# A change to a kernel

A Trainium2 kernel in raw Bass. Each change is traced through the code before it is run; then its result is given, and at the end why.

## The inputs

From the reference program:

~~~python
kernel_name = 'mk_conv_preact_d1_conv_nchw128_r2_94fca1'
~~~

The reference program's inputs, by name, type and shape:

~~~text
x: float32 [4, 64, 128, 128]
L0_conv_w_qkv: float32 [192, 64]
L0_conv_b_qkv: float32 [192]
L0_conv_w_dw: float32 [192, 1, 3, 3]
L0_conv_b_dw: float32 [192]
L0_conv_temperature: float32 [4, 1, 1]
L0_conv_w_mlp: float32 [64, 64]
L0_conv_b_mlp: float32 [64]
L0_conv_w_proj: float32 [64, 64]
L0_conv_b_proj: float32 [64]
~~~

## The kernel

This version passes the check below.

~~~python
from contextlib import ExitStack
import numpy as np
import concourse.bass as bass
from concourse import mybir
ALU = mybir.AluOpType
ACT = mybir.ActivationFunctionType
F32 = mybir.dt.float32
F16 = mybir.dt.float16
AX_X = mybir.AxisListType.X
ABSMAX = bass.bass_isa.ReduceOp.absmax
B, C, H, W = 4, 64, 128, 128
HEADS, WS = 4, 8
HW = WS * WS
QKV = 3 * C
P = 2 * C
PAIRS = B // 2
TAPS = 9
EPS = 1e-5
GROUPS = 4
GW = WS
STRIP = GROUPS * GW
BAND = 2 * WS
STRIPS = W // STRIP
BANDS = H // BAND
STEPS = PAIRS * BANDS * STRIPS
PAIR_STEPS = BANDS * STRIPS
PW = W + 2
PIX = PW * (H + 2)
HR, HC = BAND + 2, STRIP + 2
NP = BAND * GW
PASSES = 14
NPIX = GROUPS * P
WINDOWS = 2 * GROUPS
CHUNKS = BANDS
STAT_ROWS = 512 // W
STATS = H // STAT_ROWS
WSCALE = 1024.0
XSCALE = 64.0
BIAS_ROWS = 32
NEG = -3.0e38
TINY = 1.0e-12
SCALED = 2 * QKV
BIASES = 4 * QKV
def wait(engine, semaphore, value):
    if isinstance(value, int) and value <= 0:
        return
    engine.wait_ge(semaphore, value)
SCALES_SET = 24
MEANS_SET = SCALES_SET + 2
def build(nc, x, w_dw_rows, w_qkv_scale, biases, weights, inside_c, out):
    with ExitStack() as ctx:
        def sb(name, shape, dt=F32):
            return ctx.enter_context(nc.sbuf_tensor(name, shape, dt))
        def psum(name):
            return ctx.enter_context(nc.psum_tensor(name, [P, 512], F32))
        def sem(name):
            return ctx.enter_context(nc.semaphore(name))
        X = sb("X", [P, PAIRS * PIX])
        Xv = X[:].rearrange("p (j r c) -> p j r c", j=PAIRS, c=PW)
        Xr = X[:].rearrange("p (r c) -> p r c", c=PW)
        T = sb("T", [P, HR, HC])
        high_n = sb("high_n", [P, HR, HC], F16)
        low_n = sb("low_n", [P, HR, HC], F16)
        full, part = [P, 2, 2, GROUPS, HR * GW], [P, 2, 2, GROUPS, NP]
        high01 = sb("high01", full, F16)
        high2low0 = sb("high2low0", full, F16)
        high2low1 = sb("high2low1", full, F16)
        low2rows = sb("low2rows", part, F16)
        low2inside = sb("low2inside", part, F16)
        conv_w = sb("conv_w", [P, PASSES, QKV], F16)
        score_scale = sb("score_scale", [P, 1])
        v_scale = sb("v_scale", [P, 1])
        qkv = sb("qkv", [P, 2, GROUPS, 3, 2, C])
        scores = sb("scores", [P, WINDOWS, C])
        probs = scores
        probs_t = sb("probs_t", [P, GROUPS, 2, C])
        v_t = sb("v_t", [P, NPIX])
        gate = sb("gate", [P, NPIX])
        mixed = sb("mixed", [P, BAND, STRIP])
        neg_max = sb("neg_max", [P, WINDOWS])
        total = sb("total", [P, WINDOWS])
        inv_total = sb("inv_total", [P, WINDOWS])
        staged = sb("staged", [P, 2, BAND, W])
        consts = sb("consts", [P, 4 * P + 2 * HW + 3])
        ident, group_mean, mlp, proj = (consts[:, n * P:(n + 1) * P] for n in range(4))
        b_mlp = consts[:, 4 * P:4 * P + HW]
        other_head = consts[:, 4 * P + HW:4 * P + 2 * HW]
        b_proj = consts[:, 4 * P + 2 * HW:4 * P + 2 * HW + 1]
        split = consts[:, 4 * P + 2 * HW + 1:4 * P + 2 * HW + 3]
        inside_rc = sb("inside_rc", [P, H + W], F16)
        in_rows, in_cols = inside_rc[:, 0:H], inside_rc[:, H:H + W]
        stats = sb("stats", [P, STATS, 6])
        mean_var = sb("mean_var", [P, 2])
        small = sb("small", [P, 8])
        norm = sb("norm", [P, 2])
        scratch = staged[:].rearrange("p a b c -> p (a b c)")
        w_dw_b = scratch[:, 0:TAPS * QKV]
        w_full = scratch[:, TAPS * QKV:2 * TAPS * QKV]
        w_t = scratch[:, 2 * TAPS * QKV:2 * TAPS * QKV + QKV]
        temper = scratch[:, 2 * TAPS * QKV + QKV:2 * TAPS * QKV + 2 * QKV]
        w_max = scratch[:, 2 * TAPS * QKV + 2 * QKV:2 * TAPS * QKV + 3 * QKV]
        by_tap = "p (t o) -> p t o"
        high_w = w_dw_b[:, 0:TAPS * QKV // 2].bitcast(F16)
        low_w = w_dw_b[:, TAPS * QKV // 2:TAPS * QKV].bitcast(F16)
        bias = slice(C, C + BIAS_ROWS)
        dw_max, chan = gate[:, 0:QKV], gate[:, QKV:2 * QKV]
        spare = qkv[:, 1].rearrange("p g k t c -> p (g k t c)")
        b_qkv_b, b_dw_b, bias_a, bias_d = (spare[:, n * QKV:(n + 1) * QKV] for n in range(4))
        bias_hi = spare[bias, 4 * QKV:4 * QKV + QKV // 2].bitcast(F16)
        inv_chan = v_t[:, 0:QKV]
        bias_lo, bias_hi_f = v_t[bias, QKV:2 * QKV], scores[bias, 0:3].rearrange("p w c -> p (w c)")
        diagonal = scores[:, 4, :]
        conv_ps = [psum("conv_ps0"), psum("conv_ps1")]
        scores_ps = psum("scores_ps")
        gate_ps = psum("gate_ps")
        v_t_ps = psum("v_t_ps")
        probs_t_ps = psum("probs_t_ps")
        mix_ps = psum("mix_ps")
        proj_ps = psum("proj_ps")
        x_in = [sem(f"x_in{n}") for n in range(CHUNKS)]
        x_in_next = sem("x_in_next")
        weights_in = sem("weights_in")
        consts_in = sem("consts_in")
        w_max_ready = sem("w_max_ready")
        w_tempered = sem("w_tempered")
        w_product = sem("w_product")
        w_scaled = sem("w_scaled")
        w_high_ready = sem("w_high_ready")
        conv_w_ready = sem("conv_w_ready")
        low_w_ready = sem("low_w_ready")
        borders_clear = sem("borders_clear")
        chan_ready = sem("chan_ready")
        biases_used = sem("biases_used")
        setup = sem("setup")
        group_mean_done = sem("group_mean_done")
        centred = sem("centred")
        group_var_done = sem("group_var_done")
        var_ready = sem("var_ready")
        dev_ready = sem("dev_ready")
        norm_chain = sem("norm_chain")
        norm_ready = sem("norm_ready")
        high_ready = sem("high_ready")
        low_ready = sem("low_ready")
        operands_ready = sem("operands_ready")
        inside_ready = sem("inside_ready")
        conv_done = sem("conv_done")
        qkv_ready = sem("qkv_ready")
        gate_done = sem("gate_done")
        v_t_done = sem("v_t_done")
        scores_done = sem("scores_done")
        max_ready = sem("max_ready")
        masked = sem("masked")
        shifted = sem("shifted")
        exp_ready = sem("exp_ready")
        total_ready = sem("total_ready")
        inv_ready = sem("inv_ready")
        probs_ready = sem("probs_ready")
        probs_t_done = sem("probs_t_done")
        probs_t_ready = sem("probs_t_ready")
        v_t_ready = sem("v_t_ready")
        gate_biased = sem("gate_biased")
        gate_ready = sem("gate_ready")
        mix_done = sem("mix_done")
        mixed_ready = sem("mixed_ready")
        proj_done = sem("proj_done")
        out_ready = sem("out_ready")
        staged_free = sem("staged_free")
        stored = staged_free
        def patch(s, r0, c0, rows, cols):
            row = ((s >> 2) & (PAIRS * BANDS - 1)) * BAND + ((s >> 5) & (PAIRS - 1)) * 2
            return Xr[:, bass.ds(row + r0, rows), bass.ds((s & 3) * STRIP + c0, cols)]
        block = ctx.enter_context(nc.Block())
        @block.sync
        def _(sp):
            halves = x.rearrange("(j b) c h w -> j (b c) h w", j=PAIRS)
            rows = H // CHUNKS
            for n in range(CHUNKS):
                sp.dma_start(Xv[:, 0, 1 + n * rows:1 + (n + 1) * rows, 1:1 + W],
                             halves[0, :, n * rows:(n + 1) * rows, :]).then_inc(x_in[n], 16)
            sp.wait_ge(consts_in, 16 * 2)
            for n in range(CHUNKS):
                sp.dma_start(Xv[:, 1, 1 + n * rows:1 + (n + 1) * rows, 1:1 + W],
                             halves[1, :, n * rows:(n + 1) * rows, :]).then_inc(x_in_next, 16)
            bands = out.rearrange("(j b) c h w -> j (b c) h w", j=PAIRS)
            for j in range(PAIRS):
                with sp.Fori(0, BANDS // 2) as i:
                    for k in range(2):
                        sp.wait_ge(out_ready, (i * 2 + (j * BANDS + k + 1)) * STRIPS)
                        sp.wait_ge(stored, (i * 2 + (j * BANDS + k + 2)) * 16)
                        sp.dma_start(bands[j, :, bass.ds((i * 2 + k) * BAND, BAND), :],
                                     staged[:, k]).then_inc(stored, 16)
            sp.wait_ge(stored, 16 * (2 + PAIRS * BANDS))
        @block.gpsimd
        def _(pool):
            nc.gpsimd.memset(Xv[:, :, 0:H + 2:H + 1, :], 0.0)
            nc.gpsimd.memset(Xv[:, :, 1:H + 1, 0:PW:PW - 1], 0.0).then_inc(borders_clear, 1)
            nc.gpsimd.memset(small[:, 6:7], 0.0).then_inc(staged_free, 32)
            pool.wait_ge(weights_in, 16 * 3)
            nc.gpsimd.tensor_tensor(w_t, w_t, temper, ALU.mult).then_inc(w_tempered, 1)
            pool.wait_ge(w_tempered, 1)
            nc.gpsimd.partition_all_reduce(w_max, w_t, P, ABSMAX).then_inc(w_max_ready, 1)
            over = [P, TAPS, QKV]
            wf = w_full.rearrange(by_tap, t=TAPS)
            nc.gpsimd.tensor_tensor(wf, w_dw_b.rearrange(by_tap, t=TAPS), w_t.unsqueeze(1).to_broadcast(over),
                                    ALU.mult).then_inc(w_product, 1)
            pool.wait_ge(w_product, 1)
            pool.wait_ge(chan_ready, 1)
            nc.gpsimd.tensor_tensor(wf, wf, inv_chan.unsqueeze(1).to_broadcast(over), ALU.mult).then_inc(w_scaled, 1)
            pool.wait_ge(biases_used, 1)
            pool.wait_ge(w_scaled, 1)
            pool.wait_ge(consts_in, 16 * 2)
            def inside(s, k):
                wait(pool, conv_done, (s - 1) * GROUPS)
                r = in_rows[bias, bass.ds(((s >> 2) & (BANDS - 1)) * BAND, BAND)]
                c = in_cols[bias, bass.ds((s & (STRIPS - 1)) * STRIP, STRIP)].rearrange("p (g c) -> p g c", c=GW)
                over = [BIAS_ROWS, GROUPS, BAND, GW]
                for t in range(2):
                    last = nc.gpsimd.tensor_tensor(
                        low2inside[bias, k, t].rearrange("p g (r c) -> p g r c", c=GW),
                        r.unsqueeze(1).unsqueeze(3).to_broadcast(over), c.unsqueeze(2).to_broadcast(over), ALU.mult)
                last.then_inc(inside_ready, 1)
            inside(0, 0)
            inside(1, 1)
            with pool.Fori(1, STEPS // 2) as i:
                for k in range(2):
                    inside(i * 2 + k, k)
        @block.scalar
        def _(act):
            act.dma_start(scratch[:, 2 * TAPS * QKV:2 * TAPS * QKV + SCALED], w_qkv_scale).then_inc(weights_in, 16)
            act.dma_start(w_dw_b, w_dw_rows).then_inc(weights_in, 16)
            act.dma_start(spare[:, 0:BIASES], biases).then_inc(weights_in, 16)
            act.dma_start(consts[:], weights).then_inc(consts_in, 16)
            act.dma_start(inside_rc[:], inside_c).then_inc(consts_in, 16)
            def conv_weights():
                act.wait_ge(w_scaled, 1)
                act.wait_ge(chan_ready, 1)
                nc.scalar.activation(high_w, w_full, ACT.Copy).then_inc(w_high_ready, 1)
                act.wait_ge(w_high_ready, 1)
                hw, lw = (w.rearrange("p (y x o) -> p y x o", y=3, x=3) for w in (high_w, low_w))
                up, down = slice(0, C), slice(C, P)
                for first, half, of, col in ((0, up, hw, 0), (0, down, hw, 1), (6, up, hw, 2), (6, down, hw, 0),
                                             (9, down, hw, 1), (3, up, lw, 0), (3, down, lw, 1), (9, up, lw, 2)):
                    if of is lw:
                        act.wait_ge(low_w_ready, 1)
                    nc.scalar.activation(conv_w[half, first:first + 3, :], of[half, :, col, :], ACT.Copy)
                nc.scalar.activation(conv_w[up, 12, :], hw[up, 0, 2, :], ACT.Copy)
                nc.scalar.activation(conv_w[down, 12, :], hw[down, 1, 2, :], ACT.Copy)
                nc.scalar.activation(conv_w[up, 13, :], hw[up, 2, 2, :], ACT.Copy).then_inc(conv_w_ready, 1)
            def deviation(n):
                act.wait_ge(var_ready, n)
                nc.scalar.activation(small[:, 3:4], small[:, 2:3], ACT.Sqrt).then_inc(dev_ready, 1)
            def high(s):
                act.wait_ge(norm_ready, s + 1)
                wait(act, operands_ready, s)
                nc.scalar.activation(high_n[:], T[:], ACT.Copy).then_inc(high_ready, 1)
            def evacuate(s, k, g):
                act.wait_ge(conv_done, s * GROUPS + (g + 1))
                wait(act, v_t_done, s - 1)
                nc.scalar.activation(qkv[:, k, g].rearrange("p k t c -> p t k c"),
                                     conv_ps[g % 2][:, 0:2 * QKV].rearrange("p (t k c) -> p t k c", t=2, k=3),
                                     ACT.Copy).then_inc(qkv_ready, 1)
            def v_up(s):
                act.wait_ge(v_t_done, s)
                wait(act, mix_done, s - 1)
                nc.scalar.activation(v_t[:], v_t_ps[:], ACT.Identity, scale=v_scale[:, 0:1]).then_inc(v_t_ready, 1)
            def exponent(s):
                act.wait_ge(shifted, s)
                nc.scalar.activation(probs[:], scores[:], ACT.Exp, scale=score_scale[:, 0:1]).then_inc(exp_ready, 1)
            def gelu(s):
                act.wait_ge(gate_biased, s)
                nc.scalar.activation(gate[:], gate[:], ACT.Gelu).then_inc(gate_ready, 1)
                nc.scalar.activation(small[:, 7:8], small[:, 6:7], ACT.Exp)
            def probs_up(s):
                act.wait_ge(probs_t_done, s)
                wait(act, mix_done, s - 1)
                nc.scalar.activation(probs_t[:], probs_t_ps[:].rearrange("p (g u c) -> p g u c", g=GROUPS, u=2),
                                     ACT.Copy).then_inc(probs_t_ready, 1)
            def step(s, k, conv=True, prepare=True, attend=True, new_pair=0):
                if conv:
                    evacuate(s, k, 0)
                if attend:
                    exponent(s)
                if conv:
                    evacuate(s, k, 1)
                if attend:
                    v_up(s)
                if conv:
                    evacuate(s, k, 2)
                if attend:
                    probs_up(s)
                if conv:
                    evacuate(s, k, 3)
                if new_pair:
                    deviation(new_pair)
                if prepare:
                    high(s + 2)
                if attend:
                    gelu(s)
            conv_weights()
            deviation(1)
            high(0)
            high(1)
            step(0, 0, attend=False)
            act.wait_ge(setup, SCALES_SET)
            step(1, 1)
            with act.Fori(1, (PAIR_STEPS - 2) // 2) as i:
                for k in range(2):
                    step(i * 2 + k, k)
            step(PAIR_STEPS - 2, 0, new_pair=2)
            step(PAIR_STEPS - 1, 1)
            with act.Fori(PAIR_STEPS // 2, STEPS // 2 - 1) as i:
                for k in range(2):
                    step(i * 2 + k, k)
            step(STEPS - 2, 0, prepare=False)
            step(STEPS - 1, 1, prepare=False)
            step(STEPS, 0, conv=False, prepare=False)
        @block.vector
        def _(dve):
            count = [0]
            def link(ins):
                count[0] += 1
                ins.then_inc(setup, 1)
                dve.wait_ge(setup, count[0])
            def statistics(pair, n):
                rows = Xr[:, bass.ds(n * STAT_ROWS + (pair * (H + 2) + 1), STAT_ROWS), 1:1 + W]
                return nc.vector.bn_stats(stats[:, bass.ds(n, 1), :], rows)
            def normaliser(pair):
                c0 = pair * 7
                dve.wait_ge(borders_clear, 1)
                link(nc.vector.bn_aggr(mean_var[:], stats[:].rearrange("p n k -> p (n k)")))
                dve.wait_ge(group_mean_done, pair + 1)
                if pair:
                    dve.wait_ge(norm_ready, PAIR_STEPS)
                nc.vector.tensor_copy(norm[:, 0:1], proj_ps[:, 0:1]).then_inc(norm_chain, 1)
                dve.wait_ge(norm_chain, c0 + 1)
                nc.vector.tensor_tensor(small[:, 0:1], mean_var[:, 0:1], norm[:, 0:1],
                                        ALU.subtract).then_inc(norm_chain, 1)
                dve.wait_ge(norm_chain, c0 + 2)
                nc.vector.scalar_tensor_tensor(small[:, 1:2], small[:, 0:1], small[:, 0:1], mean_var[:, 1:2],
                                               op0=ALU.mult, op1=ALU.add).then_inc(centred, 1)
                dve.wait_ge(group_var_done, pair + 1)
                nc.vector.tensor_scalar(small[:, 2:3], proj_ps[:, 1:2], EPS, None, ALU.add).then_inc(var_ready, 1)
                dve.wait_ge(dev_ready, pair + 1)
                nc.vector.reciprocal(small[:, 4:5], small[:, 3:4]).then_inc(norm_chain, 1)
                dve.wait_ge(norm_chain, c0 + 3)
                nc.vector.scalar_tensor_tensor(small[:, 5:6], small[:, 4:5], small[:, 4:5], small[:, 2:3],
                                               op0=ALU.mult, op1=ALU.mult).then_inc(norm_chain, 1)
                dve.wait_ge(norm_chain, c0 + 4)
                nc.vector.tensor_scalar(small[:, 5:6], small[:, 5:6], -0.5 * XSCALE, 1.5 * XSCALE,
                                        ALU.mult, ALU.add).then_inc(norm_chain, 1)
                dve.wait_ge(norm_chain, c0 + 5)
                nc.vector.tensor_tensor(norm[:, 1:2], small[:, 4:5], small[:, 5:6], ALU.mult).then_inc(norm_chain, 1)
                for edge in (Xv[:, pair, 0:H + 2:H + 1, :], Xv[:, pair, 1:H + 1, 0:PW:PW - 1]):
                    last = nc.vector.tensor_scalar(edge, edge, norm[:, 0:1], None, ALU.add)
                last.then_inc(norm_chain, 1)
                dve.wait_ge(norm_chain, c0 + 7)
            def normalise(s):
                wait(dve, high_ready, s)
                wait(dve, operands_ready, s)
                nc.vector.tensor_scalar(T[:], patch(s, 0, 0, HR, HC), norm[:, 0:1], norm[:, 1:2],
                                        ALU.subtract, ALU.mult).then_inc(norm_ready, 1)
            def low(s):
                dve.wait_ge(high_ready, s + 1)
                nc.vector.tensor_tensor(low_n[:], T[:], high_n[:], ALU.subtract).then_inc(low_ready, 1)
            def operands(s, k, t):
                dve.wait_ge(low_ready, s + 1)
                wait(dve, conv_done, (s - 1) * GROUPS)
                upper, lower = slice(0, C), slice(C, P)
                image = slice(t * C, t * C + C)
                for to, half, of, col, row in (
                        (high01, upper, high_n, 0, 0), (high01, lower, high_n, 1, 0),
                        (high2low0, upper, high_n, 2, 0), (high2low0, lower, low_n, 0, 0),
                        (high2low1, upper, high_n, 2, 0), (high2low1, lower, low_n, 1, 0),
                        (low2rows, upper, low_n, 2, 0), (low2rows, lower, low_n, 2, 1),
                        (low2inside, upper, low_n, 2, 2)):
                    to = to[half, k, t].rearrange("p g (r c) -> p g r c", c=GW)
                    of = of[image, row:row + to.shape[2], col:col + STRIP]
                    last = nc.vector.tensor_copy(to, of.rearrange("p r (g c) -> p g r c", c=GW))
                if t == 1:
                    last.then_inc(operands_ready, 1)
            def mix(s):
                dve.wait_ge(mix_done, s - 1)
                dve.wait_ge(gate_ready, s - 1)
                wait(dve, proj_done, s - 2)
                nc.vector.tensor_tensor(
                    mixed[:].rearrange("p r (g c) -> p g r c", g=GROUPS),
                    mix_ps[:].rearrange("p (g r c) -> p g r c", g=GROUPS, c=GW),
                    gate[:].rearrange("p (g r c) -> p g r c", g=GROUPS, c=GW), ALU.mult).then_inc(mixed_ready, 1)
            def scores_up(s):
                dve.wait_ge(scores_done, s)
                wait(dve, probs_t_done, s - 1)
                over = [P, WINDOWS, C]
                nc.vector.tensor_tensor(scores[:], scores_ps[:].rearrange("p (w c) -> p w c", c=C),
                                        other_head.unsqueeze(1).to_broadcast(over), ALU.add).then_inc(masked, 1)
                dve.wait_ge(masked, s)
                nc.vector.tensor_reduce(neg_max[:], scores[:], AX_X, ALU.max, negate=True).then_inc(max_ready, 1)
                dve.wait_ge(max_ready, s)
                nc.vector.tensor_tensor(scores[:], scores[:], neg_max[:].unsqueeze(2).to_broadcast(over),
                                        ALU.add).then_inc(shifted, 1)
            def gate_up(s):
                dve.wait_ge(gate_done, s)
                wait(dve, mixed_ready, s - 1)
                nc.vector.scalar_tensor_tensor(
                    gate[:].rearrange("p (w y) -> p w y", y=HW), gate_ps[:].rearrange("p (w y) -> p w y", y=HW),
                    v_scale[:, 0:1], b_mlp.unsqueeze(1).to_broadcast([P, WINDOWS, HW]), op0=ALU.mult,
                    op1=ALU.add).then_inc(gate_biased, 1)
            def divide(s):
                dve.wait_ge(exp_ready, s)
                nc.vector.tensor_reduce(total[:], probs[:], AX_X, ALU.add).then_inc(total_ready, 1)
                dve.wait_ge(total_ready, s)
                nc.vector.reciprocal(inv_total[:], total[:]).then_inc(inv_ready, 1)
                dve.wait_ge(inv_ready, s)
                nc.vector.tensor_tensor(probs[:], probs[:],
                                        inv_total[:].unsqueeze(2).to_broadcast([P, WINDOWS, C]),
                                        ALU.mult).then_inc(probs_ready, 1)
            def residual(s):
                r = s - 2
                dve.wait_ge(proj_done, s - 1)
                dve.wait_ge(staged_free, ((r >> 2) + 1) * 16)
                to = staged[:].rearrange("p a r w -> p (a r) w")
                to = to[:, bass.ds(((r >> 2) & 1) * BAND, BAND), bass.ds((r & 3) * STRIP, STRIP)]
                nc.vector.scalar_tensor_tensor(to, proj_ps[:].rearrange("p (r c) -> p r c", c=STRIP), b_proj,
                                               patch(r, 1, 1, BAND, STRIP), op0=ALU.add,
                                               op1=ALU.add).then_inc(out_ready, 1)
            def step(s, k, prepare=True, attend=True, finish=True, ahead=True, more=()):
                if prepare:
                    low(s + 1)
                    operands(s + 1, 1 - k, 0)
                if finish:
                    mix(s)
                if attend:
                    scores_up(s)
                    gate_up(s)
                    divide(s)
                if prepare:
                    operands(s + 1, 1 - k, 1)
                for pair, n in more:
                    statistics(pair, n)
                if ahead:
                    normalise(s + 2)
                if finish:
                    residual(s)
            def scales():
                link(nc.vector.tensor_reduce(dw_max, w_dw_b.rearrange("p (t o) -> p o t", t=TAPS), AX_X, ALU.max,
                                             apply_absolute_value=True))
                for b in (b_qkv_b, b_dw_b):
                    link(nc.vector.tensor_tensor(b, b, temper, ALU.mult))
                for b in (b_qkv_b, b_dw_b):
                    link(nc.vector.scalar_tensor_tensor(b, b, -1.0, b, op0=ALU.mult, op1=ALU.max))
                dve.wait_ge(w_max_ready, 1)
                link(nc.vector.tensor_tensor(chan, w_max, b_qkv_b, ALU.max))
                link(nc.vector.tensor_tensor(chan, chan, dw_max, ALU.mult))
                link(nc.vector.tensor_tensor(chan, chan, b_dw_b, ALU.max))
                link(nc.vector.tensor_scalar(chan, chan, TINY, None, ALU.max))
                link(nc.vector.tensor_reduce(small[:, 5:6], chan[:, C:2 * C], AX_X, ALU.max))
                link(nc.vector.tensor_scalar(chan[:, C:2 * C], chan[:, C:2 * C], 0.0, small[:, 5:6], ALU.mult, ALU.add))
                link(nc.vector.reciprocal(inv_chan, chan))
                dve.wait_ge(w_product, 1)
                nc.vector.tensor_scalar(inv_chan, inv_chan, WSCALE, None, ALU.mult).then_inc(chan_ready, 1)
            def scale_columns():
                for part, column in ((0, score_scale), (2, v_scale)):
                    for half in (slice(0, C), slice(C, P)):
                        last = nc.vector.tensor_tensor(diagonal[half], chan[half, part * C:(part + 1) * C],
                                                       ident[half, half], ALU.mult)
                    link(last)
                    link(nc.vector.tensor_reduce(column[:], diagonal, AX_X, ALU.add))
                unscale = 1.0 / (WSCALE * XSCALE)
                link(nc.vector.tensor_scalar(v_scale[:], v_scale[:], unscale, None, ALU.mult))
                link(nc.vector.tensor_scalar(score_scale[:], score_scale[:], unscale * unscale, chan[:, C:C + 1],
                                             ALU.mult, ALU.mult))
            def bias_weights():
                dve.wait_ge(chan_ready, 1)
                a = bias_a[bias]
                link(nc.vector.tensor_tensor(a, a, bias_d[bias], ALU.mult))
                link(nc.vector.tensor_tensor(a, a, temper[bias], ALU.mult))
                link(nc.vector.tensor_tensor(a, a, inv_chan[bias], ALU.mult))
                link(nc.vector.tensor_copy(bias_hi, a))
                link(nc.vector.tensor_tensor(bias_lo, a, bias_hi, ALU.subtract))
                link(nc.vector.tensor_scalar(bias_hi_f, bias_hi, split[bias, 0:1], None, ALU.mult))
                nc.vector.scalar_tensor_tensor(conv_w[bias, 13, :], bias_lo, split[bias, 1:2], bias_hi_f,
                                               op0=ALU.mult, op1=ALU.add).then_inc(biases_used, 1)
                dve.wait_ge(biases_used, 1)
            def low_weights():
                dve.wait_ge(w_high_ready, 1)
                nc.vector.tensor_tensor(low_w, w_full, high_w, ALU.subtract).then_inc(low_w_ready, 1)
                dve.wait_ge(low_w_ready, 1)
            each = STATS // CHUNKS
            for n in range(CHUNKS):
                dve.wait_ge(x_in[n], 16)
                for m in range(each):
                    last = statistics(0, n * each + m)
                if n == 1:
                    dve.wait_ge(weights_in, 16 * 3)
                    scales()
                if n == 3:
                    dve.wait_ge(consts_in, 16 * 2)
                    bias_weights()
                    scale_columns()
                if n == 6:
                    low_weights()
            link(last)
            assert count[0] == SCALES_SET + 1, count
            normaliser(0)
            assert count[0] == MEANS_SET, count
            normalise(0)
            low(0)
            operands(0, 0, 0)
            operands(0, 0, 1)
            normalise(1)
            step(0, 0, attend=False, finish=False)
            step(1, 1, finish=False)
            stat_from = PAIR_STEPS - 2 - STATS // 2
            with dve.Fori(1, stat_from // 2) as i:
                for k in range(2):
                    step(i * 2 + k, k)
            dve.wait_ge(x_in_next, 16 * CHUNKS)
            with dve.Fori(stat_from // 2, (PAIR_STEPS - 2) // 2) as i:
                for k in range(2):
                    step(i * 2 + k, k, more=[(1, i * 4 + (2 * k + m - 2 * stat_from)) for m in range(2)])
            step(PAIR_STEPS - 2, 0, ahead=False)
            normaliser(1)
            normalise(PAIR_STEPS)
            step(PAIR_STEPS - 1, 1)
            with dve.Fori(PAIR_STEPS // 2, STEPS // 2 - 1) as i:
                for k in range(2):
                    step(i * 2 + k, k)
            step(STEPS - 2, 0, ahead=False)
            step(STEPS - 1, 1, prepare=False, ahead=False)
            step(STEPS, 0, prepare=False, ahead=False)
            step(STEPS + 1, 1, prepare=False, attend=False, ahead=False)
        @block.tensor
        def _(pe):
            def group_stats(n):
                pe.wait_ge(setup, MEANS_SET + n - 1)
                wait(pe, out_ready, 0 if n == 1 else PAIR_STEPS - 3)
                nc.tensor.matmul(proj_ps[:, 0:1], group_mean, mean_var[:, 0:1], start=True,
                                 stop=True).then_inc(group_mean_done, 1)
                pe.wait_ge(centred, n)
                nc.tensor.matmul(proj_ps[:, 1:2], group_mean, small[:, 1:2], start=True,
                                 stop=True).then_inc(group_var_done, 1)
            def conv(s, k, g):
                if g == 0:
                    pe.wait_ge(operands_ready, s + 1)
                    pe.wait_ge(inside_ready, s + 1)
                wait(pe, qkv_ready, s * GROUPS + (g - 1))
                for t in range(2):
                    def rows(tensor, y=0, p=P):
                        return tensor[0:p, k, t, g, y * GW:y * GW + NP]
                    passes = [rows(high01, y) for y in range(3)] * 2
                    passes += [rows(high2low0, y) for y in range(3)] + [rows(high2low1, y) for y in range(3)]
                    passes += [rows(low2rows), rows(low2inside, p=C + BIAS_ROWS)]
                    for n, pixels in enumerate(passes):
                        last = nc.tensor.matmul(conv_ps[g % 2][:, t * QKV:(t + 1) * QKV], pixels,
                                                conv_w[0:pixels.shape[0], n, :],
                                                start=(n == 0), stop=(n == len(passes) - 1))
                last.then_inc(conv_done, 1)
            def attend(s, k):
                pe.wait_ge(qkv_ready, s * GROUPS)
                wait(pe, masked, s - 1)
                wait(pe, gate_biased, s - 1)
                for g in range(GROUPS):
                    v = qkv[:, k, g, 2].rearrange("p t c -> p (t c)")
                    last = nc.tensor.matmul(gate_ps[:, g * P:(g + 1) * P], v, mlp, start=True, stop=True)
                last.then_inc(gate_done, 1)
                for g in range(GROUPS):
                    for t in range(2):
                        for u in range(2):
                            h = slice(u * HW, (u + 1) * HW)
                            last = nc.tensor.matmul(
                                scores_ps[u * C:(u + 1) * C, (2 * g + t) * C:(2 * g + t + 1) * C],
                                qkv[h, k, g, 0, t, :], qkv[h, k, g, 1, t, :], start=True, stop=True)
                last.then_inc(scores_done, 1)
                wait(pe, v_t_ready, s - 1)
                for g in range(GROUPS):
                    v = qkv[:, k, g, 2].rearrange("p t c -> p (t c)")
                    last = nc.tensor.transpose(v_t_ps[:, g * P:(g + 1) * P], v, ident)
                last.then_inc(v_t_done, 1)
            def turn_probs(s):
                pe.wait_ge(probs_ready, s)
                wait(pe, probs_t_ready, s - 1)
                for g in range(GROUPS):
                    last = nc.tensor.transpose(probs_t_ps[:, g * P:(g + 1) * P],
                                               probs[:, 2 * g:2 * g + 2, :].rearrange("p t c -> p (t c)"), ident)
                last.then_inc(probs_t_done, 1)
            def wait_for_probs(s):
                pe.wait_ge(probs_t_ready, s)
                pe.wait_ge(v_t_ready, s)
                wait(pe, mixed_ready, s - 1)
            def apply_probs(s):
                for g in range(GROUPS):
                    for u in range(2):
                        at = slice(g * P + u * HW, g * P + (u + 1) * HW)
                        for t in range(2):
                            h = slice(t * C, (t + 1) * C)
                            last = nc.tensor.matmul(mix_ps[h, at], probs_t[h, g, u, :], v_t[h, at],
                                                    start=True, stop=True)
                last.then_inc(mix_done, 1)
            def project(s):
                pe.wait_ge(mixed_ready, s - 1)
                wait(pe, out_ready, s - 2)
                nc.tensor.matmul(proj_ps[:], proj, mixed[:].rearrange("p r c -> p (r c)"), start=True,
                                 stop=True).then_inc(proj_done, 1)
            def step(s, k, convolve=True, attention=True, finish=True):
                if convolve:
                    conv(s, k, 0)
                if attention:
                    attend(s, 1 - k)
                if convolve:
                    conv(s, k, 1)
                if convolve:
                    conv(s, k, 2)
                if attention:
                    turn_probs(s)
                if convolve:
                    conv(s, k, 3)
                if attention:
                    wait_for_probs(s)
                if finish:
                    project(s)
                if attention:
                    apply_probs(s)
            pe.wait_ge(consts_in, 16 * 2)
            group_stats(1)
            pe.wait_ge(conv_w_ready, 1)
            pe.wait_ge(biases_used, 1)
            step(0, 0, attention=False, finish=False)
            step(1, 1, finish=False)
            with pe.Fori(1, (PAIR_STEPS - 2) // 2) as i:
                for k in range(2):
                    step(i * 2 + k, k)
            step(PAIR_STEPS - 2, 0)
            group_stats(2)
            step(PAIR_STEPS - 1, 1)
            with pe.Fori(PAIR_STEPS // 2, STEPS // 2) as i:
                for k in range(2):
                    step(i * 2 + k, k)
            step(STEPS, 0, convolve=False)
            step(STEPS + 1, 1, convolve=False, attention=False)
_ORDER = ("x", "w_dw_rows", "w_qkv_scale", "biases", "weights", "inside")
def _inside():
    tap = np.arange(16)
    dy, dx = tap // 3 - 1, tap % 3 - 1
    dy[TAPS:], dx[TAPS:] = 0, 0
    at = np.arange(H)
    rows = ((at + dy[:, None] >= 0) & (at + dy[:, None] < H)) * XSCALE
    cols = ((at + dx[:, None] >= 0) & (at + dx[:, None] < W)) * 1.0
    rows[TAPS + 1:] = 0
    return np.tile(np.concatenate([rows, cols], 1), (P // 16, 1)).astype(np.float16)
def _other_head():
    head = np.arange(P) % C // (C // HEADS)
    return np.where(head[:, None] == head[None, :C], 0.0, NEG).astype(np.float32)
def kernel(x, L0_conv_w_qkv, L0_conv_b_qkv, L0_conv_w_dw, L0_conv_b_dw, L0_conv_temperature, L0_conv_w_mlp,
           L0_conv_b_mlp, L0_conv_w_proj, L0_conv_b_proj):
    import concourse.bacc as _bacc
    from concourse.bass_utils import run_bass_kernel_spmd as _run
    def two(a):
        z = np.zeros_like(a)
        return np.concatenate([np.concatenate([a, z], 1), np.concatenate([z, a], 1)], 0)
    def everywhere(row):
        return np.broadcast_to(row, (P, row.size))
    w_qkv, w_dw = np.asarray(L0_conv_w_qkv), np.asarray(L0_conv_w_dw).reshape(QKV, TAPS)
    b_qkv, b_dw = np.asarray(L0_conv_b_qkv), np.asarray(L0_conv_b_dw)
    f = w_qkv.dtype
    one, none = np.ones(QKV, f), np.zeros((16 - TAPS - 1, QKV), f)
    bias_a = np.concatenate([np.broadcast_to(b_qkv, (TAPS, QKV)), b_dw[None], none] * (P // 16))
    bias_d = np.concatenate([w_dw.T, one[None], none] * (P // 16))
    per_head = np.repeat(np.asarray(L0_conv_temperature).reshape(HEADS), C // HEADS)
    temper = np.concatenate([per_head, one[:2 * C]])
    chan = np.arange(P)
    group = (0.5 * (chan[:, None] // 2 == chan[None, :] // 2)).astype(f)
    arrays = {
        "x": np.asarray(x),
        "w_dw_rows": everywhere(np.ascontiguousarray(w_dw.T).reshape(-1)),
        "w_qkv_scale": np.concatenate([np.concatenate([w_qkv.T] * 2), everywhere(temper)], 1),
        "biases": np.concatenate([everywhere(b_qkv), everywhere(b_dw), bias_a, bias_d], 1),
        "weights": np.concatenate([
            np.eye(P, dtype=f), group, two(np.asarray(L0_conv_w_mlp).T), two(np.asarray(L0_conv_w_proj).T),
            everywhere(np.asarray(L0_conv_b_mlp)), _other_head(), np.concatenate([np.asarray(L0_conv_b_proj)] * 2).reshape(P, 1),
            np.tile(np.repeat(np.eye(2, dtype=f), 16, axis=0), (P // 32, 1))], 1),
        "inside": _inside(),
    }
    nc = _bacc.Bacc("TRN2", target_bir_lowering=False, num_devices=1)
    given, args = {}, []
    for name in _ORDER:
        a = np.ascontiguousarray(arrays[name])
        given[f"in_{name}"] = a
        args.append(nc.dram_tensor(f"in_{name}", a.shape, mybir.dt.from_np(a.dtype), kind="ExternalInput").ap())
    args.append(nc.dram_tensor("out_y", (B, C, H, W), F32, kind="ExternalOutput").ap())
    build(nc, *args)
    return _run(nc, [given], core_ids=[0]).results[0]["out_y"]
~~~

## The check

Each version is built for the chip and then run in the instruction-level simulator with its race detector on. The run must end, and the outputs must be finite and agree with the reference within bounds. A version can fail by a data race, a semaphore race, a deadlock, NaN or inf, wrong values, a read of memory that it has not written, or a refusal by the build. The simulator fills memory that was never written with NaN and refuses most reads of bytes that still belong to an earlier tile.

## Change 1, to the kernel above

~~~diff
--- before.py
+++ after.py
@@ -45,8 +45,9 @@
     if isinstance(value, int) and value <= 0:
         return
     engine.wait_ge(semaphore, value)
-SCALES_SET = 24
-MEANS_SET = SCALES_SET + 2
+NORM_LINKS = 7
+MEANS_SET = 20
+SCALES_SET = MEANS_SET + 6
 def build(nc, x, w_dw_rows, w_qkv_scale, biases, weights, inside_c, out):
     with ExitStack() as ctx:
         def sb(name, shape, dt=F32):
@@ -172,12 +173,13 @@
         block = ctx.enter_context(nc.Block())
         @block.sync
         def _(sp):
+            sp.dma_start(w_dw_b, w_dw_rows).then_inc(weights_in, 16)
+            sp.dma_start(spare[:, 0:BIASES], biases).then_inc(weights_in, 16)
             halves = x.rearrange("(j b) c h w -> j (b c) h w", j=PAIRS)
             rows = H // CHUNKS
             for n in range(CHUNKS):
                 sp.dma_start(Xv[:, 0, 1 + n * rows:1 + (n + 1) * rows, 1:1 + W],
                              halves[0, :, n * rows:(n + 1) * rows, :]).then_inc(x_in[n], 16)
-            sp.wait_ge(consts_in, 16 * 2)
             for n in range(CHUNKS):
                 sp.dma_start(Xv[:, 1, 1 + n * rows:1 + (n + 1) * rows, 1:1 + W],
                              halves[1, :, n * rows:(n + 1) * rows, :]).then_inc(x_in_next, 16)
@@ -206,8 +208,11 @@
             pool.wait_ge(w_product, 1)
             pool.wait_ge(chan_ready, 1)
             nc.gpsimd.tensor_tensor(wf, wf, inv_chan.unsqueeze(1).to_broadcast(over), ALU.mult).then_inc(w_scaled, 1)
+            pool.wait_ge(w_scaled, 1)
+            pool.wait_ge(w_high_ready, 1)
+            nc.gpsimd.tensor_tensor(low_w, w_full, high_w, ALU.subtract).then_inc(low_w_ready, 1)
+            pool.wait_ge(low_w_ready, 1)
             pool.wait_ge(biases_used, 1)
-            pool.wait_ge(w_scaled, 1)
             pool.wait_ge(consts_in, 16 * 2)
             def inside(s, k):
                 wait(pool, conv_done, (s - 1) * GROUPS)
@@ -227,8 +232,6 @@
         @block.scalar
         def _(act):
             act.dma_start(scratch[:, 2 * TAPS * QKV:2 * TAPS * QKV + SCALED], w_qkv_scale).then_inc(weights_in, 16)
-            act.dma_start(w_dw_b, w_dw_rows).then_inc(weights_in, 16)
-            act.dma_start(spare[:, 0:BIASES], biases).then_inc(weights_in, 16)
             act.dma_start(consts[:], weights).then_inc(consts_in, 16)
             act.dma_start(inside_rc[:], inside_c).then_inc(consts_in, 16)
             def conv_weights():
@@ -251,7 +254,7 @@
                 nc.scalar.activation(small[:, 3:4], small[:, 2:3], ACT.Sqrt).then_inc(dev_ready, 1)
             def high(s):
                 act.wait_ge(norm_ready, s + 1)
-                wait(act, operands_ready, s)
+                wait(act, operands_ready, s * 2)
                 nc.scalar.activation(high_n[:], T[:], ACT.Copy).then_inc(high_ready, 1)
             def evacuate(s, k, g):
                 act.wait_ge(conv_done, s * GROUPS + (g + 1))
@@ -324,39 +327,41 @@
             def statistics(pair, n):
                 rows = Xr[:, bass.ds(n * STAT_ROWS + (pair * (H + 2) + 1), STAT_ROWS), 1:1 + W]
                 return nc.vector.bn_stats(stats[:, bass.ds(n, 1), :], rows)
-            def normaliser(pair):
-                c0 = pair * 7
-                dve.wait_ge(borders_clear, 1)
+            def means(pair):
                 link(nc.vector.bn_aggr(mean_var[:], stats[:].rearrange("p n k -> p (n k)")))
+            def centre(pair):
                 dve.wait_ge(group_mean_done, pair + 1)
                 if pair:
                     dve.wait_ge(norm_ready, PAIR_STEPS)
                 nc.vector.tensor_copy(norm[:, 0:1], proj_ps[:, 0:1]).then_inc(norm_chain, 1)
-                dve.wait_ge(norm_chain, c0 + 1)
+                dve.wait_ge(norm_chain, pair * NORM_LINKS + 1)
                 nc.vector.tensor_tensor(small[:, 0:1], mean_var[:, 0:1], norm[:, 0:1],
                                         ALU.subtract).then_inc(norm_chain, 1)
-                dve.wait_ge(norm_chain, c0 + 2)
+                dve.wait_ge(norm_chain, pair * NORM_LINKS + 2)
                 nc.vector.scalar_tensor_tensor(small[:, 1:2], small[:, 0:1], small[:, 0:1], mean_var[:, 1:2],
                                                op0=ALU.mult, op1=ALU.add).then_inc(centred, 1)
+            def variance(pair):
                 dve.wait_ge(group_var_done, pair + 1)
                 nc.vector.tensor_scalar(small[:, 2:3], proj_ps[:, 1:2], EPS, None, ALU.add).then_inc(var_ready, 1)
+            def normaliser(pair):
                 dve.wait_ge(dev_ready, pair + 1)
                 nc.vector.reciprocal(small[:, 4:5], small[:, 3:4]).then_inc(norm_chain, 1)
-                dve.wait_ge(norm_chain, c0 + 3)
+                dve.wait_ge(norm_chain, pair * NORM_LINKS + 3)
                 nc.vector.scalar_tensor_tensor(small[:, 5:6], small[:, 4:5], small[:, 4:5], small[:, 2:3],
                                                op0=ALU.mult, op1=ALU.mult).then_inc(norm_chain, 1)
-                dve.wait_ge(norm_chain, c0 + 4)
+                dve.wait_ge(norm_chain, pair * NORM_LINKS + 4)
                 nc.vector.tensor_scalar(small[:, 5:6], small[:, 5:6], -0.5 * XSCALE, 1.5 * XSCALE,
                                         ALU.mult, ALU.add).then_inc(norm_chain, 1)
-                dve.wait_ge(norm_chain, c0 + 5)
+                dve.wait_ge(norm_chain, pair * NORM_LINKS + 5)
                 nc.vector.tensor_tensor(norm[:, 1:2], small[:, 4:5], small[:, 5:6], ALU.mult).then_inc(norm_chain, 1)
+                dve.wait_ge(borders_clear, 1)
                 for edge in (Xv[:, pair, 0:H + 2:H + 1, :], Xv[:, pair, 1:H + 1, 0:PW:PW - 1]):
                     last = nc.vector.tensor_scalar(edge, edge, norm[:, 0:1], None, ALU.add)
                 last.then_inc(norm_chain, 1)
-                dve.wait_ge(norm_chain, c0 + 7)
+                dve.wait_ge(norm_chain, (pair + 1) * NORM_LINKS)
             def normalise(s):
                 wait(dve, high_ready, s)
-                wait(dve, operands_ready, s)
+                wait(dve, operands_ready, s * 2)
                 nc.vector.tensor_scalar(T[:], patch(s, 0, 0, HR, HC), norm[:, 0:1], norm[:, 1:2],
                                         ALU.subtract, ALU.mult).then_inc(norm_ready, 1)
             def low(s):
@@ -376,8 +381,7 @@
                     to = to[half, k, t].rearrange("p g (r c) -> p g r c", c=GW)
                     of = of[image, row:row + to.shape[2], col:col + STRIP]
                     last = nc.vector.tensor_copy(to, of.rearrange("p r (g c) -> p g r c", c=GW))
-                if t == 1:
-                    last.then_inc(operands_ready, 1)
+                last.then_inc(operands_ready, 1)
             def mix(s):
                 dve.wait_ge(mix_done, s - 1)
                 dve.wait_ge(gate_ready, s - 1)
@@ -422,7 +426,9 @@
                 nc.vector.scalar_tensor_tensor(to, proj_ps[:].rearrange("p (r c) -> p r c", c=STRIP), b_proj,
                                                patch(r, 1, 1, BAND, STRIP), op0=ALU.add,
                                                op1=ALU.add).then_inc(out_ready, 1)
-            def step(s, k, prepare=True, attend=True, finish=True, ahead=True, more=()):
+            def step(s, k, prepare=True, attend=True, finish=True, ahead=True, more=(), new_pair=0):
+                if new_pair:
+                    means(new_pair)
                 if prepare:
                     low(s + 1)
                     operands(s + 1, 1 - k, 0)
@@ -432,8 +438,13 @@
                     scores_up(s)
                     gate_up(s)
                     divide(s)
+                if new_pair:
+                    centre(new_pair)
                 if prepare:
                     operands(s + 1, 1 - k, 1)
+                if new_pair:
+                    variance(new_pair)
+                    normaliser(new_pair)
                 for pair, n in more:
                     statistics(pair, n)
                 if ahead:
@@ -441,6 +452,7 @@
                 if finish:
                     residual(s)
             def scales():
+                dve.wait_ge(weights_in, 16 * 3)
                 link(nc.vector.tensor_reduce(dw_max, w_dw_b.rearrange("p (t o) -> p o t", t=TAPS), AX_X, ALU.max,
                                              apply_absolute_value=True))
                 for b in (b_qkv_b, b_dw_b):
@@ -470,6 +482,7 @@
                                              ALU.mult, ALU.mult))
             def bias_weights():
                 dve.wait_ge(chan_ready, 1)
+                dve.wait_ge(consts_in, 16 * 2)
                 a = bias_a[bias]
                 link(nc.vector.tensor_tensor(a, a, bias_d[bias], ALU.mult))
                 link(nc.vector.tensor_tensor(a, a, temper[bias], ALU.mult))
@@ -480,33 +493,26 @@
                 nc.vector.scalar_tensor_tensor(conv_w[bias, 13, :], bias_lo, split[bias, 1:2], bias_hi_f,
                                                op0=ALU.mult, op1=ALU.add).then_inc(biases_used, 1)
                 dve.wait_ge(biases_used, 1)
-            def low_weights():
-                dve.wait_ge(w_high_ready, 1)
-                nc.vector.tensor_tensor(low_w, w_full, high_w, ALU.subtract).then_inc(low_w_ready, 1)
-                dve.wait_ge(low_w_ready, 1)
+            scales()
+            bias_weights()
             each = STATS // CHUNKS
             for n in range(CHUNKS):
                 dve.wait_ge(x_in[n], 16)
                 for m in range(each):
                     last = statistics(0, n * each + m)
-                if n == 1:
-                    dve.wait_ge(weights_in, 16 * 3)
-                    scales()
-                if n == 3:
-                    dve.wait_ge(consts_in, 16 * 2)
-                    bias_weights()
-                    scale_columns()
-                if n == 6:
-                    low_weights()
             link(last)
-            assert count[0] == SCALES_SET + 1, count
+            means(0)
+            assert count[0] == MEANS_SET, count
+            centre(0)
+            variance(0)
             normaliser(0)
-            assert count[0] == MEANS_SET, count
             normalise(0)
             low(0)
             operands(0, 0, 0)
             operands(0, 0, 1)
             normalise(1)
+            scale_columns()
+            assert count[0] == SCALES_SET, count
             step(0, 0, attend=False, finish=False)
             step(1, 1, finish=False)
             stat_from = PAIR_STEPS - 2 - STATS // 2
@@ -517,9 +523,7 @@
             with dve.Fori(stat_from // 2, (PAIR_STEPS - 2) // 2) as i:
                 for k in range(2):
                     step(i * 2 + k, k, more=[(1, i * 4 + (2 * k + m - 2 * stat_from)) for m in range(2)])
-            step(PAIR_STEPS - 2, 0, ahead=False)
-            normaliser(1)
-            normalise(PAIR_STEPS)
+            step(PAIR_STEPS - 2, 0, new_pair=1)
             step(PAIR_STEPS - 1, 1)
             with dve.Fori(PAIR_STEPS // 2, STEPS // 2 - 1) as i:
                 for k in range(2):
@@ -530,20 +534,22 @@
             step(STEPS + 1, 1, prepare=False, attend=False, ahead=False)
         @block.tensor
         def _(pe):
-            def group_stats(n):
-                pe.wait_ge(setup, MEANS_SET + n - 1)
-                wait(pe, out_ready, 0 if n == 1 else PAIR_STEPS - 3)
+            def group_mean_of(pair):
+                pe.wait_ge(setup, MEANS_SET if pair == 0 else SCALES_SET + 1)
+                wait(pe, out_ready, 0 if pair == 0 else PAIR_STEPS - 4)
                 nc.tensor.matmul(proj_ps[:, 0:1], group_mean, mean_var[:, 0:1], start=True,
                                  stop=True).then_inc(group_mean_done, 1)
-                pe.wait_ge(centred, n)
+            def group_var_of(pair):
+                pe.wait_ge(centred, pair + 1)
                 nc.tensor.matmul(proj_ps[:, 1:2], group_mean, small[:, 1:2], start=True,
                                  stop=True).then_inc(group_var_done, 1)
             def conv(s, k, g):
                 if g == 0:
-                    pe.wait_ge(operands_ready, s + 1)
                     pe.wait_ge(inside_ready, s + 1)
                 wait(pe, qkv_ready, s * GROUPS + (g - 1))
                 for t in range(2):
+                    if g == 0:
+                        pe.wait_ge(operands_ready, s * 2 + (t + 1))
                     def rows(tensor, y=0, p=P):
                         return tensor[0:p, k, t, g, y * GW:y * GW + NP]
                     passes = [rows(high01, y) for y in range(3)] * 2
@@ -600,19 +606,23 @@
                 wait(pe, out_ready, s - 2)
                 nc.tensor.matmul(proj_ps[:], proj, mixed[:].rearrange("p r c -> p (r c)"), start=True,
                                  stop=True).then_inc(proj_done, 1)
-            def step(s, k, convolve=True, attention=True, finish=True):
+            def step(s, k, convolve=True, attention=True, finish=True, new_pair=0):
                 if convolve:
                     conv(s, k, 0)
                 if attention:
                     attend(s, 1 - k)
                 if convolve:
                     conv(s, k, 1)
-                if convolve:
                     conv(s, k, 2)
+                if new_pair:
+                    group_mean_of(new_pair)
                 if attention:
                     turn_probs(s)
                 if convolve:
                     conv(s, k, 3)
+                if new_pair:
+                    group_var_of(new_pair)
+                    pe.wait_ge(var_ready, new_pair + 1)
                 if attention:
                     wait_for_probs(s)
                 if finish:
@@ -620,7 +630,8 @@
                 if attention:
                     apply_probs(s)
             pe.wait_ge(consts_in, 16 * 2)
-            group_stats(1)
+            group_mean_of(0)
+            group_var_of(0)
             pe.wait_ge(conv_w_ready, 1)
             pe.wait_ge(biases_used, 1)
             step(0, 0, attention=False, finish=False)
@@ -628,8 +639,7 @@
             with pe.Fori(1, (PAIR_STEPS - 2) // 2) as i:
                 for k in range(2):
                     step(i * 2 + k, k)
-            step(PAIR_STEPS - 2, 0)
-            group_stats(2)
+            step(PAIR_STEPS - 2, 0, new_pair=1)
             step(PAIR_STEPS - 1, 1)
             with pe.Fori(PAIR_STEPS // 2, STEPS // 2) as i:
                 for k in range(2):
~~~

### Trace

1. The hunks, in order.
 - Constants: MEANS_SET becomes 20, SCALES_SET 26, NORM_LINKS 7.
 - SP: issues the `w_dw_b` and `spare` loads; its `consts_in` wait before the pair 1 loads goes.
 - Pool: computes `low_w` from `w_full` and `high_w`.
 - ACT: loses two loads; `high` waits `operands_ready` at `s * 2`.
 - DVE: `normaliser` splits into `means`, `centre`, `variance`, `normaliser`; the `borders_clear` wait moves; `operands` increments for each t; `step` gains `new_pair`.
 - DVE prologue: `scales` and `bias_weights` come first, `scale_columns` comes after `normalise(1)`.
 - PE: `group_stats` splits in two and moves into `step`; `conv` waits per t.

2. `setup` counts. `scales` links 1+2+2+3+1+1+1+1 = 12 and `bias_weights` links 6, giving 18. `link(last)` gives 19 and `means(0)` gives 20 = MEANS_SET. `scale_columns` adds 2+2+2 = 6, giving 26 = SCALES_SET. `means(1)` gives 27, and PE waits `SCALES_SET + 1` = 27. Both asserts hold.

3. Loads from two queues. `weights_in` gets three increments of 16 and every waiter asks for 48, the full total, so arrival order is immaterial. The pair 1 loads write only the interior of `Xv[:, 1]`. Pool clears only the borders, and DVE reads that pair's interior after `x_in_next` reaches 128. Nothing there depended on `consts_in`.

4. Is Pool's `low_w` safe and legal? All operands are SBUF, with fp32 and fp16 inputs and fp16 output. `low_w` overlays the second half of `w_dw_b`. Readers of those bytes are Pool's product (`w_product` waited) and DVE's `dw_max` reduction (ahead of `chan_ready`, which Pool waited). `high_w` is covered by `pool.wait_ge(w_high_ready, 1)` and `w_full` by `w_scaled`. ACT waits `low_w_ready` before reading `lw`. `staged` is overwritten first by `residual(2)`, behind `proj_done`, whose PE chain passed `conv_w_ready`. This closes.

5. Overlays used by the late `scale_columns`. `chan` lies in `gate`, first overwritten by `gate_up(1)`; `diagonal` lies in `scores`, first overwritten by `scores_up(1)`. Both follow `scale_columns` and its links. ACT waits `setup` >= 26 before `step(1, 1)`, where `v_scale` and `score_scale` are first read. `spare` is overwritten by `evacuate(1, ...)`, behind PE's `biases_used` wait.

6. Per-t `operands_ready`. Step s gives 2s+1 and 2s+2. PE asks `s * 2 + (t + 1)`: 1 and 2 at s=0, 61 and 62 at s=30, 127 and 128 at s=63. `high(s)` and `normalise(s)` ask 2s, hence every operand of steps up to s-1. Buffer reuse still waits `conv_done` at `(s - 1) * GROUPS`. The two t groups of `conv_ps` run one after the other in a bank, so a pause between them loses no open accumulation.

7. `borders_clear` is now waited just before the edge additions. Statistics read columns `1:1 + W` and interior rows, so nothing earlier reads a border. The seven `norm_chain` increments for each pair match waits 1 to 5 and 7, then 8 to 12 and 14.

8. Does step 30 deadlock? DVE: `means(1)`, `low(31)`, operands t=0, mix, scores, divide, then `centre(1)` waits `group_mean_done` 2. PE reaches `group_mean_of(1)` after conv 30 group 2, needing `setup` 27 and `out_ready` 28. `residual(29)` makes `out_ready` 28, in DVE step 29. PE then takes `turn_probs(30)` (`probs_ready` 30 comes from `divide`, ahead of `centre`), conv group 3, and `centred` 2. ACT evacuates group 3, then `deviation(2)` waits `var_ready` 2, supplied after `group_var_done` 2. `normaliser(1)` gets `dev_ready` 2. PE waits `var_ready` 2 and projects, which serves `residual(30)`. No cycle.

9. `proj_ps` around that point. `project(29)` made `proj_done` 28, read by `residual(29)`; PE's wait on `out_ready` 28 covers the read. The column 0 read precedes `centred`, the column 1 read gives `var_ready`, and both are waited before the next project. No bank conflict.

10. `stats` for pair 1. `stat_from` = 32-2-16 = 14. Slots are 4i+2k+m-28: i=7, k=0 gives 0 and 1; s=20 (i=10, k=0) gives 12 and 13; s=29 (i=14, k=1) gives 30 and 31. All 32 are filled. Is every one complete when `bn_aggr` reads them? DVE's order now is, in step 29: `operands(30, ..., 1)`, `statistics(1, 30)`, `statistics(1, 31)`, `normalise(31)`, `residual(29)`; then step 30 starts with `means(1)`, whose first instruction is `bn_aggr`.

11. Waits between those statistics and `bn_aggr`:
 - `normalise(31)`: `high_ready` >= 31, met by `high(30)`, which required `norm_ready` 31 from step 28's `normalise(30)`; and `operands_ready` >= 62, given by operands before the two statistics.
 - `residual(29)`: r=27, `proj_done` >= 28, resting on `mixed_ready` 28 from `mix(29)`, earlier in step 29; `staged_free` >= (6+1)*16 = 112, the initial 32 plus five stores, resting on `out_ready` 20.
 - `means(1)`: its link waits for 27 only after `bn_aggr` is issued.
 
 None can be met only after slots 30 and 31 are written. Statistics of step 28 are covered, because `high(30)` waited for `normalise(30)`, which follows them.

12. Could queue order close it? The Trainium skill's VectorE page says that DRAIN does not make a same-engine read-after-write safe and that the compiler treats such a dependence as needing a semaphore. It also records that one intervening DVE op removed the stale read in measurement, and two stand here; that measurement is not an ordering edge a race detector can follow. The branch ending `Fori` is sequencer work and increments nothing. For pair 0 the code has `link(last)` before `means(0)`; pair 1 has no counterpart.

13. What ordered it before? `normaliser(1)` ran after `step(30)`, in which `low(31)` waits `high_ready` 32. `high(31)` waits `norm_ready` 32, incremented by `normalise(31)`, after both statistics. Moving `means(new_pair)` ahead of `low(s + 1)` loses that edge.

14. Other uses of the moved block. `norm` is overwritten only after `norm_ready` reaches 32, so `normalise(31)` has read it. `mean_var` was last read in pair 0's chain, long since awaited. `normalise(32)` follows the wait on `norm_chain` 14. These hold.

15. Weighing. Counts, deadlock, overlays and PSUM all close. The remaining fault is the unordered write of `stats` slots 30 and 31 against the read by pair 1's `bn_aggr`; it stands on every schedule as a missing edge, though the values may well come out right. The forecast is a data race on SBUF, with some doubt about how strictly same-engine accesses with other instructions between them are judged.

Verdict before the run: it fails with a data race (chance of passing: 20 in 100).

### Result

The version failed with a data race.

~~~text
RaceCondition: Single-core race (core 0)
READ(stats) without proper synchronization with prior op WRITE(stats) which is DVE instruction #980, but this READ is only synchronized with DVE instructions through #979.
Prior Instruction I-1332 : DVE BNStats out=[dt.float32@stats_set:R[DVE_tmp_1351][[192, 128], [1, 6]]] in=[dt.float32@X_set:R[DVE_tmp_1345][[33800, 128], [130, 4], [1, 128]]] 
Current Instruction I-1456 : DVE BNStatsAggregate out=[dt.float32@mean_var_set:[[2, 128], [1, 2]]] in=[dt.float32@stats_set:[[192, 128], [1, 192]]]  update:S[setup]++1
~~~

## Trying a fix

Steps 11 to 13 found it: I-1332, DVE #980, is a pair 1 `bn_stats`; I-1456 is `bn_aggr` in `means(1)`, synchronized only through #979. The repair must wait there for `norm_ready` 32, which `normalise(31)` raises after both last statistics; `centre`'s identical wait comes too late.

~~~diff
--- before.py
+++ after.py
@@ -329,9 +329,9 @@
                 return nc.vector.bn_stats(stats[:, bass.ds(n, 1), :], rows)
             def means(pair):
+                if pair:
+                    dve.wait_ge(norm_ready, PAIR_STEPS)
                 link(nc.vector.bn_aggr(mean_var[:], stats[:].rearrange("p n k -> p (n k)")))
             def centre(pair):
                 dve.wait_ge(group_mean_done, pair + 1)
-                if pair:
-                    dve.wait_ge(norm_ready, PAIR_STEPS)
                 nc.vector.tensor_copy(norm[:, 0:1], proj_ps[:, 0:1]).then_inc(norm_chain, 1)
                 dve.wait_ge(norm_chain, pair * NORM_LINKS + 1)
~~~

`normalise(31)` follows slots 30 and 31 in DVE order and makes `norm_ready` 32, so the wait covers every statistic before `bn_aggr`. It is already issued in step 29, so no cycle arises. The later overwrite of `norm` stays behind the moved wait, and no count changes. The remaining risk is a fault hidden in step 30's new order of `proj_ps` accesses or beyond, though its waits appear complete. Chance of passing: 88 in 100.

The patched version passed the check.

The run confirms that waiting for `norm_ready` 32 before `bn_aggr` removes the reported race and that nothing else fails the check; the patched version was not run on a chip. The patch cures the fault by moving an existing wait. That wait is not the only possible repair: issuing `means` after `low(31)` would also keep the edge. It gives up only the chance that pair 1's `bn_aggr` begins before `normalise(31)` completes; `means` stays at the head of step 30. Pair 0 needs nothing more: `link(last)` precedes `means(0)`.

## Why change 1 failed

The message sets the rule: program order on DVE does not order a read after a write; a wait or an explicit drain must. The Trainium skill's VectorE page agrees, though it found that one intervening DVE op removes the staleness. Two stand here, so a chip would probably read the right values; this was not run on one. Before the change, the wait in `low(31)` was the first to protect the read.

The trace in hindsight. The forecast was right, with the right cause. Steps 10 to 13 decided it, and they hold. Step 15's doubt about how strictly the checker judges same-engine accesses with other instructions between them is settled: it demands a wait or an explicit drain. The run of the patched version bears out the closures on deadlock, overlays and `proj_ps` in the simulator only.

To carry over. When a read is hoisted ahead of a block on the same engine, list the waits inside that block and check whether they held the only edges covering earlier writes, here those of step 29's `bn_stats`, which carry no increment of their own.
